# A change to a kernel

A Trainium2 kernel in raw Bass. Each change is traced through the code before it is run; then its result is given, and at the end why.

## The inputs

From the reference program:

~~~python
kernel_name = 'mk_gnn_preln_d2_gnn_r8_3f8e70'
~~~

The reference program's inputs, by name, type and shape:

~~~text
x: float32 [12500, 64]
src: int32 [212500]
dst: int32 [212500]
edge_attr_64: float32 [212500, 64]
L0_gnn_Wl: float32 [3, 64, 64]
L0_gnn_Wr: float32 [3, 64, 64]
L0_gnn_b: float32 [3, 64]
L1_gnn_W0: float32 [128, 64]
L1_gnn_b0: float32 [64]
L1_gnn_W1: float32 [64, 64]
L1_gnn_b1: float32 [64]
L1_gnn_W2: float32 [64, 64]
L1_gnn_b2: float32 [64]
~~~

## The kernel

This version passes the check below. Parts that the changes do not touch are left out, as marked.

~~~python
from contextlib import ExitStack
import concourse.bass as bass
from concourse import mybir
F32 = mybir.dt.float32
F16 = mybir.dt.float16
BF16 = mybir.dt.bfloat16
F8 = mybir.dt.float8e4
F8E5 = mybir.dt.float8e5
I32 = mybir.dt.int32
U8 = mybir.dt.uint8
U16 = mybir.dt.uint16
ALU = mybir.AluOpType
ACT = mybir.ActivationFunctionType
AX = mybir.AxisListType
N = 12500
E = 212500
D = 64
LAYERS = 3
EPS = 1e-5
GP = 125
GT = N // GP
GE = E // GP
P = 128
LO = 125
# ... lines 25 to 28 left out
BLOCK = DB + LO
SUBS = BLOCK // LO
# ... lines 31 to 34 left out
NG = N // G
# ... lines 36 to 44 left out
UNITS = DG // TRI
PER_GROUP = 5
BATCHES = UNITS // PER_GROUP
# ... lines 48 to 67 left out
SR = 17
NS = E // (LO * SR)
SPAN = 152
# ... lines 71 to 83 left out
def dense_path(nc, x, src, dst, attr, Wl, Wr, b, W0, b0, W1, b1, W2, b2, out, verdict, used, kept):
    with ExitStack() as ctx:
        def sb(name, shape, dt=F32, stack=ctx):
            return stack.enter_context(nc.sbuf_tensor(name, shape, dt))
# ... lines 88 to 101 left out
        low = sb("low", [P, NG], F16)
# ... lines 103 to 108 left out
        ident = sb("ident", [P, P])
        wl = sb("wl", [P, LAYERS, D])
        wr = sb("wr", [D + 1, LAYERS, D])
# ... lines 112 to 120 left out
        ps_mix = pb("ps_mix", [P, 512])
        ps_turn = pb("ps_turn", [P, 512])
        constants = sem("constants")
        sp_turns, act_turns, pe_turns, pool_turns = sem("sp_turns"), sem("act_turns"), sem("pe_turns"), sem("pool_turns")
        def by_tile(a):
            return a.rearrange("(h p) d -> p h d", p=LO)
        with ExitStack() as part:
# ... lines 128 to 192 left out
            def _(sp):
# ... lines 194 to 199 left out
                sp.dma_start(wl[0:D, :, :], Wl.rearrange("l i o -> i l o")).then_inc(ld_w, 16)
                sp.dma_start(wl[D:P, :, :], Wl.rearrange("l i o -> i l o")).then_inc(ld_w, 16)
                sp.dma_start(wr[0:D, :, :], Wr.rearrange("l i o -> i l o")).then_inc(ld_w, 16)
                sp.dma_start(wr[D:D + 1, :, :], b.unsqueeze(0)).then_inc(ld_w, 16)
# ... lines 204 to 231 left out
            def _(pool):
# ... lines 233 to 239 left out
                nc.gpsimd.memset(ident[:, :], 0.0).then_inc(pool_step, 1)
# ... lines 241 to 265 left out
            def _(pe):
# ... lines 267 to 274 left out
                nc.tensor.matmul(ps_mix[0:LO, 0:NS], ones[:, 0:LO], base_f[:, :], start=True, stop=True).then_inc(base_ps, 1)
# ... lines 276 to 311 left out
            def _(act):
# ... lines 313 to 317 left out
                nc.scalar.activation(H[0][:, :, 0:D], Y[:, :, :], ACT.Relu, scale=1.0 / LOW_SCALE).then_inc(act_step, 1)
                act.wait_ge(act_step, 1)
                nc.scalar.activation(X[:, :, :], H[0][:, :, 0:D], ACT.Copy, scale=LOW_SCALE).then_inc(halved, 1)
# ... lines 321 to 326 left out
                for n, (first, last) in enumerate(fours(0, NT)):
                    act.wait_ge(off_turned, n + 1)
                    nc.scalar.copy(off_T[:, LO * first:LO * last], ps_off[n % 2][:, 0:LO * (last - first)]).then_inc(off_copied, 1)
                n = 0
                for part_ in PARTS:
                    for first, last in fours(*part_):
# ... lines 333 to 335 left out
                        nc.scalar.copy(col[:, LO * first:LO * last], ps_S[1][:, 0:LO * (last - first)]).then_inc(idx_copied, 1)
            @block.vector
            def _(dve):
# ... lines 339 to 368 left out
                nc.vector.tensor_tensor(Y[:, :, :], X[:, :, :], m.unsqueeze(2).broadcast_to((LO, HI, D)),
                                        ALU.subtract).then_inc(centred, 1)
                dve.wait_ge(squared, 1)
                v = stat[:, 1, :]
                step(nc.vector.tensor_reduce(v, X[:, :, :], AX.X, ALU.add))
# ... lines 374 to 381 left out
                step(nc.vector.tensor_scalar(wl[0:D, :, :], wl[0:D, :, :], A_SCALE, None, ALU.mult))
                step(nc.vector.tensor_scalar(wl[D:P, :, :], wl[D:P, :, :], A_SCALE / LOW_SCALE, None, ALU.mult))
                step(nc.vector.tensor_scalar(w0a[D:P, :], w0a[D:P, :], 1.0 / LOW_SCALE, None, ALU.mult))
                dve.wait_ge(halved, 1)
                step(nc.vector.scalar_tensor_tensor(H[0][:, :, D:2 * D], Y[:, :, :], 0.0, X[:, :, :], ALU.max, ALU.subtract))
# ... lines 387 to 391 left out
                step(nc.vector.tensor_tensor(rel3, rel3, ps_mix[0:LO, 0:NS].unsqueeze(2).broadcast_to((LO, NS, SR)), ALU.subtract))
# ... lines 393 to 403 left out
                step(nc.vector.scalar_tensor_tensor(in_span, rel_f, SPAN - 0.5, in_span, ALU.is_lt, ALU.mult))
                step(nc.vector.tensor_reduce(flags[0:LO, 1:2], in_span, AX.X, ALU.add))
# ... lines 406 to 409 left out
                nc.vector.tensor_scalar(below[0:1, nl:nl + FIRST_S], base_f[:, 0:FIRST_S], float(DENSE - SPAN), None, ALU.is_gt).then_inc(dve_step, 1)
# ... lines 411 to 414 left out
                step(nc.vector.tensor_scalar(base_sp[:, :], base_f[:, FIRST_S:NS], float(SP_COLS - SPAN), None, ALU.min))
                step(nc.vector.tensor_reduce(wrong, below[0:1, 0:nl + NS], AX.X, ALU.max))
# ... lines 417 to 419 left out
                step(nc.vector.tensor_tensor(off, off, limit[:, :].unsqueeze(2).broadcast_to((LO, NT, P)), ALU.subtract))
# ... lines 421 to 426 left out
                def source(k, first, last):
# ... lines 428 to 431 left out
                    step(nc.vector.tensor_scalar(hi_f[:, at, :], hi_f[:, at, :], magic, None, ALU.subtract))
# ... lines 433 to 443 left out
                step(nc.vector.tensor_reduce(flags[0:LO, 0:1], ps_cnt, AX.X, ALU.add))
# ... lines 445 to 450 left out
        A1 = A1S[:, :].bitcast(U16)
        def counts(a, q):
            row = a[0:LO, (q // 2) * DB:(q // 2 + 1) * DB].bitcast(F8)
            return row.rearrange("p (w b) -> p w b", b=2)[:, :, q % 2]
        def tile_of(q):
# ... lines 456 to 462 stand in the diff
        big = sb("big", [LO, SUBS, D])
        top = sb("top", [LO, 2])
        S_sp = sb("S_sp", [P, SP_COLS])
        ramp_s = sb("ramp_s", [LO, SR, S_WORDS], U16)
        here_s = sb("here_s", [LO, SR, S_WORDS], U16)
        onehot_s = sb("onehot_s", [P, 3, SR, S_WORDS], I32)
        chunk_in = [[sem(f"chunk_in{l}_{c}") for c in range(CHUNKS)] for l in range(1, LAYERS)]
# ... lines 470 to 472 left out
        def hold(eng, turns, sem_, value, *more):
            eng.wait_ge(sem_, value)
            for s_, v_ in more:
                eng.wait_ge(s_, v_)
            eng.sem_inc(turns, 1)
        def fixed(i):
            return isinstance(i, int)
        def has_sparse(j):
            return SKEW <= j < NB - 1 if fixed(j) else True
        def subs(j):
            return SUBS if has_sparse(j) else SUBS - 1
# ... lines 484 to 487 left out
        class Node:
            def __init__(self, layer, stack):
                def s(name):
                    return sem(f"{name}{layer}", stack)
                self.summed, self.scaled = s("summed"), s("scaled")
                self.in_, self.hT_in, self.mixed = s("node_in"), s("hT_in"), s("mixed")
                self.gath = [pool_dma_sem(f"gath{layer}_{i}") for i in range(2)]
# ... lines 495 to 502 stand in the diff
            nc.gpsimd.memset(S_sp[:, :], 0.0).then_inc(nd.gzero, 1)
            for g in range(GC):
                if g >= 2:
                    pool.wait_ge(nd.gsummed, g - 1)
# ... lines 507 to 512 left out
        def gather_dve_hot(dve, nd, u, *free):
            at = bass.ds((u + (FIRST_S - 1)) * SR, SR)
            for s_, v_ in free:
                dve.wait_ge(s_, v_)
            if not (fixed(u) and u == 1):
                dve.wait_ge(nd.ghot, u - 1)
            nc.vector.tensor_tensor(here_s[:, :, :], ramp_s[:, :, :], rel_word[:, at].unsqueeze(2).broadcast_to((LO, SR, S_WORDS)),
                                    ALU.is_equal).then_inc(nd.ghere, 1)
            if not (fixed(u) and u == 1):
                dve.wait_ge(nd.gsummed, u - 1)
            dve.wait_ge(nd.ghere, u)
            nc.vector.tensor_tensor(onehot_s[0:LO, 2, :, :], here_s[:, :, :],
                                    rel_value[:, at].unsqueeze(2).broadcast_to((LO, SR, S_WORDS)), ALU.mult).then_inc(nd.ghot, 1)
        def gather_pe_sum(pe, nd, u, m, par, G2, to):
            slot = 1 - par
            more = [(nd.gath[slot], (m + par) * (16 * SR))]
            if not (fixed(u) and u == 1):
                more.append((nd.gadded, u - 1))
            hold(pe, pe_turns, nd.ghot, u, *more)
# ... lines 532 to 535 left out
        def gather_dve_add(dve, nd, u, of):
            base = dve.value_load(base_sp[0:1, bass.ds(u - 1, 1)], min_val=0, max_val=SP_COLS - SPAN)
            at = S_sp[:, bass.ds(base, SPAN)]
            dve.wait_ge(nd.gsummed, u)
            if fixed(u) and u == 1:
                dve.wait_ge(nd.gzero, 1)
            nc.vector.tensor_tensor(at, at, of, ALU.add).then_inc(nd.gadded, 1)
# ... lines 543 to 558 stand in the diff
            dense = nc.vector.tensor_tensor(scaled[:, 0:DB], ps_S[bank][:, 0:DB], rcb[:, 0:DB], ALU.mult)
            if has_sparse(j):
                nc.vector.scalar_tensor_tensor(scaled[:, DB:BLOCK], S_sp[:, bass.ds((j - SKEW) * LO + (DENSE - SP_FIRST), LO)], 1.0 / A_SCALE,
                                               rcb[:, DB:BLOCK], ALU.mult, ALU.mult).then_inc(nd.scaled, 1)
# ... lines 563 to 583 stand in the diff
        def node_act_low(act, nd, j):
            n = subs(j)
            act.wait_ge(nd.resid, j + 1)
            nc.scalar.activation(halves[:, 0:n, D:2 * D], big[:, 0:n, :], ACT.Copy, scale=LOW_SCALE).then_inc(nd.low, 1)
        def node_dve_place(dve, nd, l, j):
            to = H[(l + 1) % 2]
            dve.wait_ge(nd.low, j + 1)
# ... lines 591 to 600 stand in the diff
            n = subs(j) * LO
            sp.dma_start(rcb[:, 0:n], rcnt_d[0:1, bass.ds(BLOCK * j, n)].broadcast_to((P, n))).then_inc(nd.in_, 16)
        def node_sp_load_turned(sp, nd, l, j):
            if not (fixed(j) and j == 0):
                hold(sp, sp_turns, nd.mixed, j)
                if l < LAYERS - 1:
                    hold(sp, sp_turns, nd.stored, j * 16)
            n = subs(j)
            sp.dma_start(hT_in[0:D, 0:n * LO], h_T[l][:, bass.ds(BLOCK * j, n * LO)]).then_inc(nd.hT_in, 16)
        def node_sp_rows(sp, nd, l, j):
            hold(sp, sp_turns, nd.low, j + 1)
            sp.dma_start(dense_rows(h_tab[l + 1], j), halves[:, 0:SUBS - 1, :]).then_inc(nd.rows_d, 16)
            if has_sparse(j):
                sp.dma_start(sparse_rows(h_tab[l + 1], j), halves[:, SUBS - 1, :]).then_inc(nd.rows_s, 16)
        def node_sp_store(sp, nd, l, j):
            n = subs(j)
            hold(sp, sp_turns, nd.copied, j + 1)
            sp.dma_start(h_T[l + 1][:, bass.ds(BLOCK * j, n * LO)], hT_out[:, 0:n * LO]).then_inc(nd.stored, 16)
# ... lines 619 to 622 left out
        with ExitStack() as part:
# ... lines 624 to 642 left out
            ramp_ok, onehots, built, rows_ok = bs("ramp_ok"), bs("onehots"), bs("built"), bs("rows_ok")
            act_evacuated, dve_evacuated = bs("act_evacuated"), bs("dve_evacuated")
            code_step, here_step = bs("code_step"), bs("here_step")
            a_stored = [bs("a_stored0"), bs("a_stored1")]
            nd = Node(0, part)
# ... lines 648 to 654 stand in the diff
                    body(i // 2, i % 2)
                with eng.Fori(3, NB // 2 - 1) as m:
                    body(m, 0)
                    body(m, 1)
                for i in range(NB - 2, NB + 2):
                    body(i // 2, i % 2)
            def does(i, lag):
                return 0 <= i - lag < NB if fixed(i) else True
            def has_chunk(i):
                return 1 <= i <= GC if fixed(i) else True
            def by_dve(k):
                return k % PER_GROUP == PER_GROUP - 1
            def evacuated_by(i, k):
                if by_dve(k):
                    return dve_evacuated, i * BATCHES + k // PER_GROUP + 1
                return act_evacuated, i * (UNITS - BATCHES) + k - k // PER_GROUP + 1
# ... lines 671 to 675 left out
            def _(sp):
                def body(m, par):
                    i = m * 2 + par
                    if does(i, 1):
                        hold(sp, sp_turns, act_evacuated, i * (UNITS - BATCHES))
                        hold(sp, sp_turns, dve_evacuated, i * BATCHES)
                        for c in range(CHUNKS):
                            at = slice(c * CHUNK_WORDS, (c + 1) * CHUNK_WORDS)
                            sp.dma_start(matrix[bass.ds(i - 1, 1), :, at].rearrange("o p c -> (o p) c"),
# ... lines 685 to 694 stand in the diff
                        for c in range(CHUNKS):
                            load_chunk(sp, 1, 0, c)
                turns(sp, body)
                sp.wait_ge(a_stored[1], 16 * CHUNKS * (NB // 2))
                node_sp_all_stored(sp, nd)
# ... lines 700 to 709 left out
            def _(pe):
                pe.wait_ge(ramp_ok, 5)
                def body(m, par):
                    i = m * 2 + par
                    for k in range(UNITS):
                        if does(i, 0):
                            batch = k // PER_GROUP
                            slot = (par + batch) % 2
                            if k % PER_GROUP == 0:
                                hold(pe, pe_turns, onehots, i * BATCHES + batch + 1)
                            if k >= PS_SLOTS:
                                hold(pe, pe_turns, *evacuated_by(i, k - PS_SLOTS))
                            elif not (fixed(i) and i == 0):
                                hold(pe, pe_turns, *evacuated_by(i - 1, k + UNITS - PS_SLOTS))
# ... lines 724 to 728 left out
                        if does(i, 1):
                            if k == 0:
                                more = [(nd.scaled, i - 2)] if not (fixed(i) and i < 3) else []
                                hold(pe, pe_turns, act_evacuated, i * (UNITS - BATCHES), (dve_evacuated, i * BATCHES), *more)
# ... lines 733 to 737 left out
                        if does(i, 2) and k == 4:
                            node_pe_mix(pe, nd, 0, i - 2)
                        if does(i, 2) and k == 9:
                            node_pe_turn(pe, nd, i - 2)
                        if has_chunk(i) and k == 20:
                            gather_pe_sum(pe, nd, i, m, par, G2, gsum)
                turns(pe, body)
            @block.scalar
            def _(act):
                def body(m, par):
                    i = m * 2 + par
                    for k in range(UNITS):
                        if does(i, 0) and not by_dve(k):
                            more = []
                            if k == 0 and not (fixed(i) and i < 2):
                                more = [(nd.summed, i - 1)]
                                more.append((rows_ok, i - 1))
                                more.append((a_stored[par], (i - par) * (8 * CHUNKS)))
                            hold(act, act_turns, built, i * UNITS + k + 1, *more)
                            nc.scalar.activation(words_of(par, k), counted(par, k), ACT.Copy).then_inc(act_evacuated, 1)
# ... lines 758 to 765 stand in the diff
                nc.vector.memset(hT_in[D:D + 1, :], 1.0).then_inc(ramp_ok, 1)
                dve.wait_ge(ramp_ok, 5)
                def code(i):
                    at = bass.ds(i * DG, DG)
# ... lines 770 to 772 left out
                    if not (fixed(i) and i == 0):
                        dve.wait_ge(onehots, i * BATCHES)
# ... lines 775 to 777 left out
                    step(nc.vector.tensor_scalar(byte_of[:, 1, :], low[:, at], float(LO // 2), None, ALU.add), 4)
# ... lines 779 to 782 left out
                def batch_of(i, b, slot):
                    n = i * BATCHES + b
                    at = slice(b * W, (b + 1) * W)
                    if not (fixed(i) and i == 0 and b < 2):
                        dve.wait_ge(built, (n - 1) * PER_GROUP)
                    if not (fixed(i) and i == 0 and b == 0):
# ... lines 789 to 801 left out
                def body(m, par):
                    i = m * 2 + par
                    for b in range(BATCHES):
                        if does(i, 2) and b == 0:
                            node_dve_scale(dve, nd, i - 2, par)
                        if does(i, 0) and b < BATCHES - 1:
                            batch_of(i, b + 1, (par + b + 1) % 2)
                        if does(i, -1) and b == BATCHES - 1:
                            code(i + 1)
                            batch_of(i + 1, 0, 1 - par)
                        if does(i, 1) and b == 0:
# ... lines 813 to 824 stand in the diff
                            k = b * PER_GROUP + PER_GROUP - 1
                            dve.wait_ge(built, i * UNITS + k + 1)
                            if b == 0 and not (fixed(i) and i < 2):
                                dve.wait_ge(nd.summed, i - 1)
                                dve.wait_ge(rows_ok, i - 1)
# ... lines 830 to 833 left out
                nc.vector.tensor_reduce(flags[:, 2:3], rowmax[:, :], AX.X, ALU.max).then_inc(rows_ok, 1)
        edges = sb("edges", [LO, 2, SR, D])
        edge_halves = sb("edge_halves", [LO, 2, SR, 2 * D], F16)
        emax = low[0:LO, SR * 2 * D:SR * 2 * D + 2 * NS].bitcast(F32)
        G2 = [low[:, 0:SR * 2 * D], col[:, 0:SR * 2 * D]]
# ... lines 839 to 842 left out
        ps_sum = [ps_build[1][:, k, 0:SPAN] for k in range(2)]
        gsum = ps_build[0][:, 1, 0:SPAN]
        class Chunk:
            def __init__(self, half, slot, shift):
                self.half, self.slot, self.shift, self.e = half, slot, shift, half * 2 + slot
                self.s = (self.e + FIRST_E) % NS if fixed(half) else self.e + shift
                self.early = fixed(half) and half == 0
# ... lines 850 to 853 left out
            def act_high(self, act):
# ... lines 855 to 857 left out
                nc.scalar.activation(edge_halves[:, self.slot, :, 0:D], edges[:, self.slot, :, :], ACT.Copy).then_inc(ehigh, 1)
            def act_low(self, act):
                act.wait_ge(eresid, self.e + 1)
                nc.scalar.activation(edge_halves[:, self.slot, :, D:2 * D], edges[:, self.slot, :, :], ACT.Copy,
                                     scale=LOW_SCALE).then_inc(esplit, 1)
                act.wait_ge(esplit, self.e + 1)
                if not (fixed(self.e) and self.e + 2 >= NS):
                    Chunk(self.half + 1, self.slot, self.shift).act_fetch(act)
            def dve_hot(self, dve, *free):
                at = bass.ds(self.s * SR, SR)
                dve.wait_ge(edges_in[self.slot], (self.half + 1) * 32)
                nc.vector.tensor_reduce(emax[:, bass.ds(self.s, 1)], edges[:, self.slot, :, :], AX.XY, ALU.max,
                                        apply_absolute_value=True).then_inc(emaxed, 1)
                if not (fixed(self.e) and self.e == 0):
# ... lines 872 to 878 left out
                nc.vector.tensor_tensor(edges[:, self.slot, :, :], edges[:, self.slot, :, :], edge_halves[:, self.slot, :, 0:D],
                                        ALU.subtract).then_inc(eresid, 1)
# ... lines 881 to 885 left out
            def pe_sum(self, pe):
# ... lines 887 to 889 left out
                hold(pe, pe_turns, hot, self.e + 1, *waits)
# ... lines 891 to 894 left out
            def dve_add(self, dve):
                base = dve.value_load(base_i[0:1, bass.ds(self.s, 1)], min_val=0, max_val=N - 1)
                at = SE[:, bass.ds(base, SPAN)]
# ... lines 898 to 902 left out
        def layer(l):
            last_layer = l == LAYERS - 1
            with ExitStack() as part:
# ... lines 906 to 912 left out
                if last_layer:
                    st = lsb("st", [LO, 3, SUBS])
                    rest = H_all[1][:, :, :].rearrange("p h d -> p (h d)").bitcast(F32)
                    spare = rest[0:LO, :]
                    x1, xc, sq, x1b, result, x_in = [spare[:, SUBS * D * k:SUBS * D * (k + 1)].rearrange("p (k d) -> p k d", d=D) for k in range(6)]
# ... lines 918 to 927 left out
                def turns(eng, body):
                    for i in range(6):
                        body(i // 2, i % 2)
                    if last_layer:
# ... lines 932 to 947 left out
                def multiplies(u):
                    return u < NB if fixed(u) else True
                def has_node(u):
                    return u >= 1 if fixed(u) else True
                def has_gather(u):
                    return 1 <= u <= GC if fixed(u) else True
                def edges_of(m, par, shift_):
                    u = m * 2 + par
                    if fixed(u) and not 0 <= u < (LATE_TURNS if last_layer else NB):
# ... lines 957 to 963 left out
                def _(sp):
                    if last_layer:
                        sp.wait_ge(zeroed, 1)
                    def body(m, par, shift_=0):
                        u = m * 2 + par
                        def chunk(c):
                            if fixed(u) and u >= NB - 1:
                                if not last_layer and u == NB - 1:
                                    sp.wait_ge(consumed[c], NB)
                                    load_chunk(sp, l + 1, 0, c)
                                return
                            hold(sp, sp_turns, consumed[c], u + 1)
                            load_chunk(sp, l, u + 1, c)
                        chunk(0)
                        if has_node(u) and last_layer:
                            hold(sp, sp_turns, x1_ok, u)
                        if multiplies(u):
                            node_sp_load(sp, nd, l, u)
                            if last_layer:
                                sp.dma_start(x_in[:, 0:SUBS - 1, :], dense_rows(x, u)).then_inc(x_ok, 16)
                                if has_sparse(u):
                                    sp.dma_start(x_in[:, SUBS - 1, :], sparse_rows(x, u)).then_inc(xs_ok, 16)
                            if last_layer or not has_node(u):
# ... lines 987 to 999 stand in the diff
                            sp.dma_start(dense_rows(out, u - 1), result[:, 0:SUBS - 1, :]).then_inc(out_d, 16)
                            if has_sparse(u - 1):
                                sp.dma_start(sparse_rows(out, u - 1), result[:, SUBS - 1, :]).then_inc(out_s, 16)
                    turns(sp, body)
                    if last_layer:
# ... lines 1005 to 1009 left out
                def _(pool):
                    if not last_layer:
# ... lines 1012 to 1014 left out
                def _(pe):
                    def body(m, bank, shift_=0):
                        u = m * 2 + bank
                        at = dict(zip((50, 86) if fixed(u) and u == 0 else (30, 84) if last_layer else (12, 60), edges_of(m, bank, shift_)))
                        j = u - 1
                        for h in range(HI):
                            c = h // CHUNK
                            if multiplies(u):
                                if h == 0 and not (fixed(u) and u < 2):
                                    hold(pe, pe_turns, nd.scaled, u - 1)
                                if h % CHUNK == 0:
                                    hold(pe, pe_turns, loaded[c], u * 16 + 16)
# ... lines 1027 to 1034 left out
                            if has_gather(u) and h == (97 if last_layer else 92):
                                gather_pe_sum(pe, nd, u, m, bank, G2, gsum)
                            if not has_node(u):
                                continue
                            n = subs(j)
                            if h == (14 if last_layer else 20):
                                node_pe_mix(pe, nd, l, j)
                            if h == 52 and not last_layer:
                                node_pe_turn(pe, nd, j)
                            if last_layer:
                                if h == 58:
                                    hold(pe, pe_turns, normed, u)
                                    for k in range(n):
                                        last2 = nc.tensor.transpose(ps_turn[0:D, LO * k:LO * (k + 1)], xc[:, k, :], ident[0:LO, 0:LO])
                                    last2.then_inc(turned2, 1)
                                if h == 66:
                                    hold(pe, pe_turns, h2_ok, u, (aggd, u))
                                    nc.tensor.matmul(ps_build[0][0:D, 0, 0:n * LO], w0a[:, :], agg[:, 0:n * LO], start=True, stop=False)
                                    nc.tensor.matmul(ps_build[0][0:D, 0, 0:n * LO], w0v[:, :], h2T[:, 0:n * LO], start=False, stop=True).then_inc(p0, 1)
                                if h == 78:
                                    hold(pe, pe_turns, y0_ok, u)
                                    nc.tensor.matmul(ps_build[0][0:D, 0, 0:n * LO], w1[:, :], y0[:, 0:n * LO], start=True, stop=True).then_inc(p1, 1)
                                if h == 90:
                                    hold(pe, pe_turns, y1_ok, u)
                                    for k in range(n):
                                        last2 = nc.tensor.matmul(ps_mix[0:LO, D * (SUBS + k):D * (SUBS + k + 1)], y1[:, LO * k:LO * (k + 1)], w2[:, :],
# ... lines 1061 to 1064 left out
                def _(act):
                    first = Chunk(turn0, 0, 0)
                    if not last_layer:
# ... lines 1068 to 1071 left out
                    def body(m, par, shift_=0):
                        u = m * 2 + par
                        j = u - 1
                        second, next_ = edges_ahead(m, par, shift_)
                        if not last_layer:
                            for c in second:
                                c.act_high(act)
                            for c in second:
# ... lines 1080 to 1090 stand in the diff
                        if has_node(u):
                            n = subs(j)
                            act.wait_ge(centred, u)
                            nc.scalar.activation(sq[:, 0:n, :], xc[:, 0:n, :], ACT.Square).then_inc(squared, 1)
                            act.wait_ge(varied, u)
# ... lines 1096 to 1098 left out
                        if has_node(u):
                            act.wait_ge(turned2, u)
                            nc.scalar.activation(h2T[:, 0:n * LO], ps_turn[0:D, 0:n * LO], ACT.Relu).then_inc(h2_ok, 1)
                        for c in second:
                            c.act_low(act)
                        if has_node(u):
                            act.wait_ge(p0, u)
                            nc.scalar.activation(y0[:, 0:n * LO], ps_build[0][0:D, 0, 0:n * LO], ACT.Relu, bias=b01[:, 0:1]).then_inc(y0_ok, 1)
                        for c in next_:
                            c.act_high(act)
                        if has_node(u):
                            act.wait_ge(p1, u)
                            nc.scalar.activation(y1[:, 0:n * LO], ps_build[0][0:D, 0, 0:n * LO], ACT.Relu, bias=b01[:, 1:2]).then_inc(y1_ok, 1)
# ... lines 1112 to 1115 left out
                def _(dve):
# ... lines 1117 to 1120 left out
                    def chain(u, j, n):
                        wide = (LO, n, D)
                        dve.wait_ge(nd.mixed, u)
# ... lines 1124 to 1126 left out
                        nc.vector.tensor_tensor(x1[:, 0:n, :], ps_mix[0:LO, 0:n * D].rearrange("p (k d) -> p k d", d=D),
                                                x_in[:, 0:n, :], ALU.add).then_inc(x1_ok, 1)
                        dve.wait_ge(x1_ok, u)
                        steps(u, 1, nc.vector.tensor_reduce(st[:, 0, 0:n], x1[:, 0:n, :], AX.X, ALU.add))
                        steps(u, 2, nc.vector.tensor_scalar(st[:, 0, 0:n], st[:, 0, 0:n], 1.0 / D, None, ALU.mult))
                        nc.vector.tensor_tensor(xc[:, 0:n, :], x1[:, 0:n, :], st[:, 0, 0:n].unsqueeze(2).broadcast_to(wide),
                                                ALU.subtract).then_inc(centred, 1)
                        nc.vector.tensor_tensor(x1b[:, 0:n, :], x1[:, 0:n, :], b2_bc[:, :].unsqueeze(1).broadcast_to(wide), ALU.add).then_inc(x1b_ok, 1)
                        dve.wait_ge(squared, u)
                        steps(u, 3, nc.vector.tensor_reduce(st[:, 1, 0:n], sq[:, 0:n, :], AX.X, ALU.add))
# ... lines 1137 to 1141 left out
                    def body(m, bank, shift_=0):
                        u = m * 2 + bank
                        j = u - 1
                        n = subs(j)
                        now = edges_of(m, bank, shift_)
                        second, next_ = edges_ahead(m, bank, shift_)
                        if has_node(u):
                            node_dve_scale(dve, nd, j, 1 - bank)
                        if has_node(u) and last_layer:
                            more = []
# ... lines 1152 to 1160 left out
                        if not last_layer:
                            for c in now[:1]:
                                c.dve_add(dve)
                            if has_node(u):
                                node_dve_resid(dve, nd, j)
                        free = [(hot, c.e + 1) for c in second] if second else []
                        if has_gather(u):
                            gather_dve_hot(dve, nd, u, *free)
                        if last_layer:
                            for c in now[:1]:
                                c.dve_add(dve)
                        if has_node(u) and not last_layer:
# ... lines 1173 to 1175 left out
                        if has_node(u) and last_layer:
# ... lines 1177 to 1190 left out
                    if last_layer:
                        dve.wait_ge(emaxed, NS)
                        nc.vector.tensor_reduce(top[:, 1:2], emax[:, :], AX.X, ALU.max).then_inc(emaxed, 1)
                        dve.wait_ge(emaxed, NS + 1)
                        nc.vector.tensor_tensor(flags[0:LO, 3:4], flags[0:LO, 3:4], top[:, 1:2], ALU.max).then_inc(emaxed, 1)
        for l in range(1, LAYERS):
            layer(l)
        with ExitStack() as part:
# ... lines 1199 to 1207 left out
            def _(pe):
                pe.wait_ge(set_, 1)
                pe.wait_ge(tested, 1)
                nc.tensor.matmul(ps_mix[0:1, 0:4], ones_c[:, :], tests[:, :], start=True, stop=True).then_inc(added, 1)
            @block.vector
            def _(dve):
# ... lines 1214 to 1217 left out
                nc.vector.tensor_scalar(sums[:, 0:2], ps_mix[0:1, 0:2], float(E), None, ALU.not_equal).then_inc(step, 1)
                nc.vector.tensor_scalar(sums[:, 2:4], ps_mix[0:1, 2:4], 0.5, None, ALU.is_gt).then_inc(step, 1)
                dve.wait_ge(step, 4)
                nc.vector.tensor_reduce(verdict[0:1, 0:1], sums[:, :], AX.X, ALU.max).then_inc(step, 1)
                dve.wait_ge(step, 5)
def general_path(nc, x, src, dst, attr, Wl, Wr, b, W0, b0, W1, b1, W2, b2, out):
    with ExitStack() as ctx:
        def sb(name, shape, dt=F32):
            return ctx.enter_context(nc.sbuf_tensor("g_" + name, shape, dt))
# ... lines 1227 to 1235 left out
        S = sb("S", [GP, GT, D + 1])
# ... lines 1237 to 1240 left out
        ident = sb("ident", [GP, GP])
# ... lines 1242 to 1279 left out
        with ExitStack() as part:
# ... lines 1281 to 1288 left out
            def _(sp):
# ... lines 1290 to 1299 left out
                sp.dma_start(bias[:, LAYERS, :], b2.unsqueeze(0).broadcast_to((GP, D))).then_inc(loaded, 16)
# ... lines 1301 to 1308 left out
                sp.wait_ge(stored, 16 * (2 * LAYERS + 3))
                sp.wait_ge(loaded, 16 * 14)
            @block.gpsimd
            def _(pool):
                nc.gpsimd.memset(ident[:, :], 0.0).then_inc(const_step, 1)
# ... lines 1314 to 1330 left out
            def _(dve):
# ... lines 1332 to 1338 left out
                dve.wait_ge(stored, 16 * (2 * LAYERS + 2))
# ... lines 1340 to 1346 left out
        def edge_block(i):
            with ExitStack() as part:
                def s(name):
                    return part.enter_context(nc.semaphore(f"g_{name}{i}"))
# ... lines 1351 to 1374 left out
                def _(pe):
                    with pe.Fori(0, GE) as j:
                        pe.wait_ge(indexed, j + 1)
                        nc.tensor.transpose(ps_dst[:, :], dcol[:, 0:1].broadcast_to((GP, GP)), ident[:, :]).then_inc(transposed, 1)
# ... lines 1379 to 1400 left out
        def node_block(i):
            last = i == LAYERS
            with ExitStack() as part:
                def s(name):
                    return part.enter_context(nc.semaphore(f"g_{name}n{i}"))
                landed, joined, turned, turned_sb, mixed = s("landed"), s("joined"), s("turned"), s("turned_sb"), s("mixed")
# ... lines 1407 to 1420 left out
                def _(pe):
                    with pe.Fori(0, GT) as t:
                        pe.wait_ge(joined, t + 1)
                        nc.tensor.transpose(ps_T[:, :], cat[:, :], ident[:, :]).then_inc(turned, 1)
                        pe.wait_ge(turned_sb, t + 1)
                        if not last:
                            nc.tensor.matmul(ps_a[:, :], catT[:, :], w[:, i, :], start=True, stop=True).then_inc(mixed, 1)
                        else:
# ... lines 1429 to 1434 left out
                            nc.tensor.matmul(ps_a[:, :], y1[:, :], w2[:, :], start=True, stop=True).then_inc(mixed, 1)
                @block.scalar
                def _(act):
                    if last:
                        with act.Fori(0, GT) as t:
                            act.wait_ge(y0_ps, t + 1)
                            nc.scalar.activation(y0[:, :], ps_y0[:, :], ACT.Relu, bias=bias01[:, 0:1]).then_inc(y0_sb, 1)
                            act.wait_ge(y1_ps, t + 1)
                            nc.scalar.activation(y1[:, :], ps_y1[:, :], ACT.Relu, bias=bias01[:, 1:2]).then_inc(y1_sb, 1)
# ... lines 1444 to 1447 left out
                def _(dve):
# ... lines 1449 to 1453 left out
                    with dve.Fori(0, GT) as t:
# ... lines 1455 to 1461 left out
                        dve.wait_ge(turned, t + 1)
                        nc.vector.tensor_copy(catT[:, :], ps_T[:, :]).then_inc(turned_sb, 1)
                        dve.wait_ge(mixed, t + 1)
# ... lines 1465 to 1531 left out
~~~

## The check

Each version is built for the chip and then run in the instruction-level simulator with its race detector on. The run must end, and the outputs must be finite and agree with the reference within bounds. A version can fail by a data race, a semaphore race, a deadlock, NaN or inf, wrong values, a read of memory that it has not written, or a refusal by the build. The simulator fills memory that was never written with NaN and refuses most reads of bytes that still belong to an earlier tile.

## Change 1, to the kernel above

~~~diff
--- before.py
+++ after.py
@@ -456,7 +456,6 @@
             return q // 2 + HI2 * (q % 2)
         rcb = sb("rcb", [P, BLOCK])
         hT_in = sb("hT_in", [D + 1, BLOCK])
-        h_rows = sb("h_rows", [LO, SUBS, D])
         scaled = sb("scaled", [P, BLOCK])
         hT_out = hT_in[0:D, :]
         halves = sb("halves", [LO, SUBS, 2 * D], F16)
@@ -495,8 +494,8 @@
                 self.ghot, self.ghere, self.gsummed, self.gadded, self.gzero = (
                     s("ghot"), s("ghere"), s("gsummed"), s("gadded"), s("gzero"))
                 if layer < LAYERS - 1:
-                    self.acted, self.turned, self.high, self.resid, self.low, self.placed = (
-                        s("acted"), s("turned"), s("high"), s("resid"), s("low"), s("placed"))
+                    self.turned, self.high, self.resid, self.low, self.placed = (
+                        s("turned"), s("high"), s("resid"), s("low"), s("placed"))
                     self.step, self.copied, self.stored, self.rows_d, self.rows_s = (
                         s("node_step"), s("copied"), s("stored"), s("rows_d"), s("rows_s"))
         def gather_pool(pool, nd, l, G2):
@@ -543,16 +542,24 @@
             dve.wait_ge(nd.gadded, u)
         def node_pe_mix(pe, nd, l, j):
             hold(pe, pe_turns, nd.scaled, j + 1, (nd.hT_in, 16 * j + 16))
+            if l < LAYERS - 1:
+                n = subs(j) * LO
+                nc.tensor.matmul(ps_mix[0:D, 0:n], wl[:, l, :], scaled[:, 0:n], start=True, stop=False)
+                nc.tensor.matmul(ps_mix[0:D, 0:n], wr[:, l, :], hT_in[:, 0:n], start=False, stop=True).then_inc(nd.mixed, 1)
+                return
             for k in range(subs(j)):
                 to, at = ps_mix[0:LO, D * k:D * (k + 1)], slice(LO * k, LO * (k + 1))
                 nc.tensor.matmul(to, scaled[:, at], wl[:, l, :], start=True, stop=False)
                 last = nc.tensor.matmul(to, hT_in[:, at], wr[:, l, :], start=False, stop=True)
             last.then_inc(nd.mixed, 1)
         def node_pe_turn(pe, nd, j):
-            hold(pe, pe_turns, nd.acted, j + 1)
+            more = [] if fixed(j) and j == 0 else [(nd.step, 2 * j)]
+            hold(pe, pe_turns, nd.copied, j + 1, *more)
             for k in range(subs(j)):
-                last = nc.tensor.transpose(ps_turn[0:D, LO * k:LO * (k + 1)], h_rows[:, k, :], ident[0:LO, 0:LO])
+                last = nc.tensor.transpose(ps_turn[0:LO, D * k:D * (k + 1)], hT_out[:, LO * k:LO * (k + 1)], ident[0:D, 0:D])
             last.then_inc(nd.turned, 1)
+        def turned_rows(n):
+            return ps_turn[0:LO, 0:n * D].rearrange("p (k d) -> p k d", d=D)
         def node_dve_scale(dve, nd, j, bank):
             dve.wait_ge(nd.in_, 16 * j + 16)
             dve.wait_ge(nd.summed, j + 1)
@@ -563,21 +570,23 @@
             else:
                 dense.then_inc(nd.scaled, 1)
         def node_act_relu(act, nd, j):
+            n = subs(j) * LO
+            act.wait_ge(nd.mixed, j + 1)
+            nc.scalar.activation(hT_out[:, 0:n], ps_mix[0:D, 0:n], ACT.Relu).then_inc(nd.copied, 1)
+        def node_act_high(act, nd, j):
             n = subs(j)
-            mixed = ps_mix[0:LO, 0:n * D].rearrange("p (k d) -> p k d", d=D)
-            act.wait_ge(nd.mixed, j + 1)
+            act.wait_ge(nd.turned, j + 1)
             if not (fixed(j) and j == 0):
                 act.wait_ge(nd.placed, j)
                 act.wait_ge(nd.rows_d, j * 16)
             if not (fixed(j) and j <= SKEW):
                 act.wait_ge(nd.rows_s, (j - SKEW) * 16)
-            nc.scalar.activation(halves[:, 0:n, 0:D], mixed, ACT.Relu).then_inc(nd.high, 1)
-            nc.scalar.activation(h_rows[:, 0:n, :], mixed, ACT.Relu).then_inc(nd.acted, 1)
+            nc.scalar.activation(halves[:, 0:n, 0:D], turned_rows(n), ACT.Copy).then_inc(nd.high, 1)
         def node_dve_resid(dve, nd, j):
             n = subs(j)
-            dve.wait_ge(nd.acted, j + 1)
-            nc.vector.tensor_tensor(big[:, 0:n, :], h_rows[:, 0:n, :], halves[:, 0:n, 0:D], ALU.subtract).then_inc(nd.resid, 1)
-            nc.vector.tensor_reduce(top[:, 0:1], h_rows[:, 0:n, :], AX.XY, ALU.max).then_inc(nd.step, 1)
+            dve.wait_ge(nd.high, j + 1)
+            nc.vector.tensor_tensor(big[:, 0:n, :], turned_rows(n), halves[:, 0:n, 0:D], ALU.subtract).then_inc(nd.resid, 1)
+            nc.vector.tensor_reduce(top[:, 0:1], turned_rows(n), AX.XY, ALU.max).then_inc(nd.step, 1)
             dve.wait_ge(nd.step, 2 * j + 1)
             nc.vector.tensor_tensor(flags[0:LO, 3:4], flags[0:LO, 3:4], top[:, 0:1], ALU.max).then_inc(nd.step, 1)
             dve.wait_ge(nd.step, 2 * j + 2)
@@ -591,10 +600,6 @@
             if has_sparse(j):
                 nc.vector.tensor_copy(to[:, bass.ds((j - SKEW) + TILES_D, 1), :], halves[:, SUBS - 1:SUBS, :])
             nc.vector.tensor_copy(to[:, bass.ds(j * (SUBS - 1), SUBS - 1), :], halves[:, 0:SUBS - 1, :]).then_inc(nd.placed, 1)
-        def node_act_turn(act, nd, j):
-            n = subs(j)
-            act.wait_ge(nd.turned, j + 1)
-            nc.scalar.copy(hT_out[:, 0:n * LO], ps_turn[0:D, 0:n * LO]).then_inc(nd.copied, 1)
         def node_sp_load(sp, nd, l, j):
             if not (fixed(j) and j == 0):
                 hold(sp, sp_turns, nd.scaled, j)
@@ -648,7 +653,7 @@
             A = [A0[:, :], A1]
             windows = [p_[:, :, :].rearrange("p b (w c) -> p (b w) c", c=256)[:, 0:TRI, 0:COLS] for p_ in ps_build]
             countrow = [a[:, WORDS:WORDS + DB] for a in A]
-            gsum = ps_mix[:, SUBS * D:SUBS * D + SPAN]
+            gsum = ps_turn[:, SUBS * D:SUBS * D + SPAN]
             block = part.enter_context(nc.Block())
             def turns(eng, body):
                 for i in range(6):
@@ -685,10 +690,11 @@
                                          A[1 - par][:, at]).then_inc(a_stored[1 - par], 16)
                         node_sp_load(sp, nd, 0, i - 1)
                     if does(i, 2):
-                        node_sp_rows(sp, nd, 0, i - 2)
                         node_sp_store(sp, nd, 0, i - 2)
                     if does(i, 1):
                         node_sp_load_turned(sp, nd, 0, i - 1)
+                    if does(i, 2):
+                        node_sp_rows(sp, nd, 0, i - 2)
                     if fixed(i) and i == NB:
                         sp.wait_ge(a_stored[0], 16 * CHUNKS * (NB // 2))
                         sp.wait_ge(nd.summed, NB - 1)
@@ -758,8 +764,9 @@
                         if does(i, 2) and k == 5:
                             node_act_relu(act, nd, i - 2)
                         if does(i, 2) and k == 11:
+                            node_act_high(act, nd, i - 2)
+                        if does(i, 2) and k == 17:
                             node_act_low(act, nd, i - 2)
-                            node_act_turn(act, nd, i - 2)
                 turns(act, body)
             @block.vector
             def _(dve):
@@ -813,12 +820,12 @@
                             dve.wait_ge(act_evacuated, i * (UNITS - BATCHES))
                             dve.wait_ge(dve_evacuated, i * BATCHES)
                             nc.vector.tensor_reduce(rowmax[:, bass.ds(i - 1, 1)], countrow[1 - par], AX.X, ALU.max).then_inc(rows_ok, 1)
-                        if does(i, 2) and b == 1:
+                        if has_chunk(i) and b == 1:
+                            gather_dve_hot(dve, nd, i)
+                        if does(i, 2) and b == 2:
                             node_dve_resid(dve, nd, i - 2)
-                        if does(i, 2) and b == 3:
+                        if does(i, 2) and b == BATCHES - 1:
                             node_dve_place(dve, nd, 0, i - 2)
-                        if has_chunk(i) and b == 2:
-                            gather_dve_hot(dve, nd, i)
                         if has_chunk(i) and b == BATCHES - 1:
                             gather_dve_add(dve, nd, i, gsum)
                         if does(i, 0):
@@ -987,13 +994,13 @@
                                 node_sp_load_turned(sp, nd, l, u)
                         chunk(1)
                         if has_node(u) and not last_layer:
-                            node_sp_rows(sp, nd, l, u - 1)
+                            node_sp_store(sp, nd, l, u - 1)
                         chunk(2)
-                        if has_node(u) and not last_layer:
-                            node_sp_store(sp, nd, l, u - 1)
-                        chunk(3)
                         if multiplies(u) and has_node(u) and not last_layer:
                             node_sp_load_turned(sp, nd, l, u)
+                        if has_node(u) and not last_layer:
+                            node_sp_rows(sp, nd, l, u - 1)
+                        chunk(3)
                         chunk(4)
                         if has_node(u) and last_layer:
                             hold(sp, sp_turns, out_ok, u)
@@ -1080,11 +1087,11 @@
                                 c.act_low(act)
                             if has_node(u):
                                 node_act_relu(act, nd, j)
-                                node_act_low(act, nd, j)
                             for c in next_:
                                 c.act_high(act)
                             if has_node(u):
-                                node_act_turn(act, nd, j)
+                                node_act_high(act, nd, j)
+                                node_act_low(act, nd, j)
                             for c in next_:
                                 c.act_low(act)
                             return
~~~

### Trace

1. The hunks, in order.
- The declarations: `h_rows` and the semaphore `acted` are removed.
- `node_pe_mix`: for non-last layers it writes a transposed product `ps_mix[0:D, 0:n]`.
- `node_pe_turn`: waits `copied` and `step`, reads `hT_out`, writes `ps_turn[0:LO, D*k:...]`; `turned_rows` views that.
- `node_act_relu`: writes `hT_out`, increments `copied`. New `node_act_high`: reads `ps_turn`, writes `halves`.
- `node_dve_resid`: reads `ps_turn` instead of `h_rows`. `node_act_turn` is removed.
- Layer 0: `gsum` moves from `ps_mix` to `ps_turn[:, SUBS*D:...]`.
- Layer 0 SP: the order becomes store, load_turned, rows. ACT: high at k=11, low at k=17. DVE: hot at b=1, resid at b=2, place at b=BATCHES-1.
- Layer 1: SP order becomes store, chunk(2), load_turned, rows, chunk(3); ACT order becomes relu, `next_` high, node high, node low.

2. Removed names. `acted` was waited on by `node_pe_turn` and `node_dve_resid`; both now wait on `copied` and `high`. `h_rows` has no reader left among the printed lines. This closes.

3. Mix operands. `wl[:, l, :]` is [128, 64] stationary and `scaled[:, 0:n]` is [128, n] moving, giving [64, n]. The second pair is [65, 64] and [65, n], also [64, n]. The old `ps_turn[0:D, 0:n * LO]` was 512 wide and held SUBS*LO columns, so n fits 512, one PSUM bank. The result is the transpose of the old one. The bias sits in row D of `wr`, against `hT_in[D:D+1]`, which is memset to 1.0. The first matmul of the group starts and the second accumulates over the same columns. Values are right.

4. Transpose operands. `hT_out[:, LO*k:LO*(k+1)]` is [64, 125] and the output [125, 64]; `ident[0:D, 0:D]` is 64 by 64, and `ident` is [P, P]. Legal.

5. Does `ps_turn` meet two engines at once in layer 0, now that `gsum` shares its bank? PE writes `gsum` at k=20. ACT reads the bank in `node_act_high` and DVE in `node_dve_resid`. At k=20 of turn i the PE does `hold(pe, pe_turns, onehots, i * BATCHES + batch + 1)` with batch 4. That batch is made by `batch_of(i, b + 1, ...)` at b=3, after resid at b=2 in DVE order, and resid ends with `dve.wait_ge(nd.step, 2 * j + 2)`. Resid itself waited on `high`, so the ACT read is over too. That holds while i is below NB; whether GC reaches past NB-1 depends on left-out lines.

6. The opposite direction: DVE reads `gsum` at b=BATCHES-1 of turn i, and PE transposes into the bank at k=9 of turn i+1. Before that the PE has passed `node_pe_mix` at k=4, waiting on `scaled`, which DVE increments at b=0 of turn i+1, after `dve.wait_ge(nd.gadded, u)`. Ordered.

7. Does `ps_turn` of block j overwrite readers of block j-1? `copied, j + 1` comes from ACT, whose previous `node_act_low` waited on `resid, j`; `(nd.step, 2 * j)` adds the max reduction. `ps_mix` of j+1 follows `copied, j+1` in PE order. Both close.

8. Deadlock in layer 0, turn i. DVE at b=2 emits `batch_of(i, 3)` first, then resid waits for ACT k=11. ACT k=11 needs units up to 11 built, and the PE needs batch 2, emitted at b=1. The DVE-evacuated units 4 and 9 were done at the ends of b=0 and b=1. PE k=9 needs `copied` from ACT k=5, which needs the mix at PE k=4. ACT k=17 needs batch 3, already emitted. Place at the last b waits on k=17, and the gather add on PE k=20. No cycle appears.

9. The buffer `hT_in` is now used in a new way. `hT_out = hT_in[0:D, :]`, so the PE transposes read bytes of `hT_in`. Formerly the transposes read `h_rows`, and `copied` followed `turned`. Who overwrites `hT_in`, and does the writer wait for those reads? The writer is `sp.dma_start(hT_in[0:D, 0:n * LO], ...)` in `node_sp_load_turned`, with waits `hold(sp, sp_turns, nd.mixed, j)` and `hold(sp, sp_turns, nd.stored, j * 16)`.

10. Layer 0, turn i=2. PE: `mix(0)` at k=4 increments `mixed` to 1. ACT: relu writes `hT_out`, `copied` becomes 1. From there two things are released independently. PE at k=9 passes `copied, 1` and transposes `hT_out`, raising `turned` when done. SP passes `copied, 1` in `node_sp_store(0)`, and the store raises `stored` to 16. SP then runs `node_sp_load_turned(sp, nd, 0, 1)`: `mixed` is 1 and `stored` is 16, so both waits are met and the DMA writes `hT_in[0:D]`. Neither wait is downstream of `turned`.

11. Could an earlier SP wait in the same turn order it? The waits on `act_evacuated` and `dve_evacuated` at i times a count name work of turn i-1. `node_sp_load` waits on `scaled, 1`, which precedes the mix. `copied, 1` precedes the transposes. The one wait that would follow them is `hold(sp, sp_turns, nd.low, j + 1)` in `node_sp_rows`, since low follows resid, high and `turned`. The diff puts that call after `node_sp_load_turned`. The suspicion stays open: read and overwrite are unordered.

12. The same pair in a middle turn, i=10: transposes of block 8 read `hT_out`, while load_turned(9) waits `mixed >= 9` and `stored >= 144`. Again only the mix and store of block 8. The last pair is i=NB, where load_turned(NB-1) follows store(NB-2). The PE can lag, since k=5..9 also wait on window evacuation, while the SP path has only two DMAs. A late PE would transpose block 9's input.

13. Layer 1 for comparison. There load_turned follows `chunk(2)`, which holds `consumed[2], u + 1`. With `c = h // CHUNK` and five chunks over HI=100 (chunk calls 0 to 4), chunk 2 covers h=40..59 and the transposes are issued at h=52. The increment is in left-out lines; if it stands at the chunk's end, it follows them, and the Trainium skill says MATMULs complete in program order. At u=NB-1 SP still does `sp.wait_ge(consumed[c], NB)`. Layer 1 is thus probably covered, and layer 0 has no counterpart.

14. Layer 1 ACT order: DVE resid now waits for a node high that comes after `next_` `act_high`. The waits in `act_high` are left out, so it stays undecided, and it comes later than layer 0 anyway.

15. Weighing: operands, PSUM sharing and layer 0 waits hold. The certain fault is the unordered pair on `hT_in[0:D]` in layer 0: PE transposes of block i-2 against the SP load of block i-1, first at i=2, present on every schedule as a missing edge. The forecast is a data race; wrong values would need the PE to be late in practice.

Verdict before the run: it fails with a data race (chance of passing: 10 in 100).

### Result

The version failed with a data race.

~~~text
RaceCondition: Single-core race (core 0)
WRITE(hT_in) without proper synchronization with prior op READ(hT_in) which is PE instruction #677, but this WRITE is only synchronized with PE instructions through #644. The current op is SDMA packets on HWDGE queue of SP (qSPDynamicHW) engines 0,1,2,3,4,5,6,7,8,9,10,11,12,13,14,15 (#61 on engine 0).
Prior Instruction I-3135 :  PE Matmult out=[dt.float32@ps_turn_set:[[512, 125], [1, 64]]] in=[dt.float32@ident_set:[[128, 64], [1, 64]], dt.float32@hT_in_set:[[500, 64], [1, 125]]] start_tensor_calc=True stop_tensor_calc=True is_transpose=True tile_size=(64, 128) tile_position=(0, 0) 
Current Instruction I-1071 :  SP DMACopy out=[dt.float32@hT_in_set:[[500, 64], [1, 375]]] in=[dt.float32@h_T0_set+500:[[13000, 64], [1, 375]]] queue=qSPDynamicHW mode=Copy oob_is_err=True cce_op=AluOpType.bypass single_packet=False ant_dge_precooked=False  update:S[hT_in0]+=16
~~~

## Trying a fix

Steps 9 to 12 found this fault. The unsynchronized WRITE is the SP load I-1071, 375 columns into `hT_in`; the prior READ is the PE transpose I-3135, #677. The load's coverage ends at PE #644, since `mixed` and `stored` omit `turned`. In non-last layers the load must wait on `turned`.

~~~diff
--- before.py
+++ after.py
@@ -608,5 +608,5 @@
         def node_sp_load_turned(sp, nd, l, j):
             if not (fixed(j) and j == 0):
-                hold(sp, sp_turns, nd.mixed, j)
+                hold(sp, sp_turns, nd.turned if l < LAYERS - 1 else nd.mixed, j)
                 if l < LAYERS - 1:
                     hold(sp, sp_turns, nd.stored, j * 16)
~~~

`turned` at j counts the last transpose of block j-1, and the mix precedes it in PE order, so one wait covers both reads; the store keeps its own. Both non-last layers are mended, and the hold count is unchanged. No cycle shows: the transposes need only `copied` and an earlier block's `step`. Remaining risks are waits in left-out lines of layer 1 and the `gsum` bank in the last turns of layer 0. Chance of passing: 82 in 100.

The patched version passed the check.

The run confirms that the missing order against `turned` was the fault. The patch cures it: the refill now follows the transposes, and the mix, earlier in PE order, stays covered. The overlap of the refill with those transposes, which it removes, was the fault itself. The try's "need only" is too narrow: the hold of the transposes names only `copied` and `step`, but in PE order they also stand behind the holds on `onehots` and on evacuated windows in layer 0, and behind those on `loaded` in layer 1. The run ended, so none of these closed a cycle. Whether layer 1 needed the wait is not shown. Calling `node_sp_rows` first would also order the load, behind `low`. The patched version was not run on a chip.

## Why change 1 failed

A buffer that another engine reads may be refilled by a DMA only after every read by that engine of the bytes it overwrites has finished, and a wait has to show that, on a semaphore raised by the last such read or by work ordered after it. The rule comes from the message and from the Trainium skill's architecture page, which calls unsynced concurrent access to the same memory a real hazard.

Before the change the transposes read `h_rows`, and `node_act_turn` raised `copied` only after `turned`, so `stored` implied finished transposes. With change 1 `copied` is raised before the transposes, so `stored` no longer implies that they are done, and a chip adds no such ordering; whether the PE lags enough to read the next block's bytes was not run.

The trace in hindsight. The forecast was right. Steps 10 and 11 decided it: the refill's two waits are met without the transposes, and the call that would have followed them comes too late in SP's order.

Steps 5, 13 and 14 leaned on left-out lines: the value of GC, the place of the `consumed` increment, and the waits in `act_high`. The patched version passed, so layer 1's ACT order closes no deadlock under the check. The pass does not show whether layer 1 needed the wait, because the repair guards every layer before the last.

To carry over. When a change makes an engine read an alias of a DMA's destination, check that each refill waits on a semaphore raised by that read or by work ordered after it, especially if a wait that used to imply it now fires earlier.
